# A change to a kernel

A Trainium2 kernel in Tile. Each change is traced through the code before it is run; then its result is given, and at the end why.

## The reference

~~~python
import numpy as np
import jax
import jax.numpy as jnp
def _softmax(x, axis=-1):
    return jax.nn.softmax(x, axis=axis)
def _gelu(x):
    return jax.nn.gelu(x, approximate=True)
def _silu(x):
    return jax.nn.silu(x)
def _sigmoid(x):
    return jax.nn.sigmoid(x)
def _layernorm(x, axis=-1, eps=1e-05):
    m = jnp.mean(x, axis=axis, keepdims=True)
    v = jnp.var(x, axis=axis, keepdims=True)
    return (x - m) / jnp.sqrt(v + eps)
def _scatter_add(tgt, idx, src, axis=0):
    return tgt.at[idx].add(src)
def _segment_sum(src, seg, n):
    return jax.ops.segment_sum(src, seg, n)
kernel_name = 'mk_gnn_resnorm_d1_gnn_r8_b32963'
def setup_inputs(seed: int=0):
    np.random.seed(seed)
    _w = jnp.asarray
    def _rec_inputs():
        import jax
        import jax.numpy as jnp
        _gk = jax.random.key(seed)
        x = -0.000202 + 1 * jax.random.normal(jax.random.fold_in(_gk, 1), (6250, 128), jnp.float32)
        src = jax.random.randint(jax.random.fold_in(_gk, 2), (100000,), 0, 6250, jnp.int32)
        dst = jax.random.randint(jax.random.fold_in(_gk, 3), (100000,), 0, 6250, jnp.int32)
        _o = jnp.argsort(dst, stable=True)
        src = src[_o]
        dst = dst[_o]
        edge_attr_4 = 0.000714719 + 1.00021 * jax.random.normal(jax.random.fold_in(_gk, 11), (100000, 4), jnp.float32)
        return (x, src, dst, edge_attr_4)
    x, src, dst, edge_attr_4 = _rec_inputs()
    def _L0_gnn_setup():
        import jax, jax.numpy as jnp
        import numpy as np
        N = 6250
        E = 100000
        H = 128
        ED = 4
        def layer_norm(x, g, b, eps=1e-05):
            mu = jnp.mean(x, axis=-1, keepdims=True)
            var = jnp.mean(jnp.square(x - mu), axis=-1, keepdims=True)
            return (x - mu) * jax.lax.rsqrt(var + eps) * g + b
        key = jax.random.key(seed)
        ks = jax.random.split(key, 12)
        def lin(k, fan_in, fan_out):
            bound = 1.0 / np.sqrt(fan_in)
            kw, kb = jax.random.split(k)
            W = jax.random.uniform(kw, (fan_in, fan_out), minval=-bound, maxval=bound, dtype=jnp.float32)
            b = jax.random.uniform(kb, (fan_out,), minval=-bound, maxval=bound, dtype=jnp.float32)
            return (W, b)
        node_features = jax.random.normal(ks[0], (N, H), dtype=jnp.float32)
        edge_index = jax.random.randint(ks[1], (2, E), 0, N, dtype=jnp.int32)
        edge_features = jax.random.normal(ks[2], (E, ED), dtype=jnp.float32)
        mW1, mb1 = lin(ks[3], 2 * H + ED, H)
        mW2, mb2 = lin(ks[4], H, H)
        uW1, ub1 = lin(ks[5], 2 * H, H)
        uW2, ub2 = lin(ks[6], H, H)
        ln_g = jnp.ones((H,), dtype=jnp.float32)
        ln_b = jnp.zeros((H,), dtype=jnp.float32)
        return {'node_features': node_features, 'edge_features': edge_features, 'mW1': mW1, 'mb1': mb1, 'mW2': mW2, 'mb2': mb2, 'uW1': uW1, 'ub1': ub1, 'uW2': uW2, 'ub2': ub2, 'ln_g': ln_g, 'ln_b': ln_b, 'edge_index': edge_index}
    _L0_gnn_all = _L0_gnn_setup()
    _L0_gnn_in = {k: v for k, v in _L0_gnn_all.items() if k in ('mW1', 'mb1', 'mW2', 'mb2', 'uW1', 'ub1', 'uW2', 'ub2', 'ln_g', 'ln_b')}
    del _L0_gnn_all
    return {'x': x, 'src': src, 'dst': dst, 'edge_attr_4': edge_attr_4, 'L0_gnn_mW1': _L0_gnn_in['mW1'], 'L0_gnn_mb1': _L0_gnn_in['mb1'], 'L0_gnn_mW2': _L0_gnn_in['mW2'], 'L0_gnn_mb2': _L0_gnn_in['mb2'], 'L0_gnn_uW1': _L0_gnn_in['uW1'], 'L0_gnn_ub1': _L0_gnn_in['ub1'], 'L0_gnn_uW2': _L0_gnn_in['uW2'], 'L0_gnn_ub2': _L0_gnn_in['ub2'], 'L0_gnn_ln_g': _L0_gnn_in['ln_g'], 'L0_gnn_ln_b': _L0_gnn_in['ln_b']}
def reference(x, src, dst, edge_attr_4, L0_gnn_mW1, L0_gnn_mb1, L0_gnn_mW2, L0_gnn_mb2, L0_gnn_uW1, L0_gnn_ub1, L0_gnn_uW2, L0_gnn_ub2, L0_gnn_ln_g, L0_gnn_ln_b):
    import jax
    import jax.numpy as jnp
    def _L0_gnn_ref(node_features, edge_features, mW1, mb1, mW2, mb2, uW1, ub1, uW2, ub2, ln_g, ln_b, edge_index):
        import jax, jax.numpy as jnp
        import numpy as np
        N = 6250
        E = 100000
        H = 128
        ED = 4
        def layer_norm(x, g, b, eps=1e-05):
            mu = jnp.mean(x, axis=-1, keepdims=True)
            var = jnp.mean(jnp.square(x - mu), axis=-1, keepdims=True)
            return (x - mu) * jax.lax.rsqrt(var + eps) * g + b
        src = edge_index[0]
        dst = edge_index[1]
        msg_in = jnp.concatenate([node_features[src], node_features[dst], edge_features], axis=1)
        h = jax.nn.silu(msg_in @ mW1 + mb1)
        messages = h @ mW2 + mb2
        aggregated = jax.ops.segment_sum(messages, dst, num_segments=N)
        upd_in = jnp.concatenate([node_features, aggregated], axis=1)
        u = jax.nn.silu(upd_in @ uW1 + ub1)
        updated = u @ uW2 + ub2
        return layer_norm(node_features + updated, ln_g, ln_b)
    edge_index = jnp.stack([src, dst])
    x = _layernorm(x + _L0_gnn_ref(x, edge_attr_4, L0_gnn_mW1, L0_gnn_mb1, L0_gnn_mW2, L0_gnn_mb2, L0_gnn_uW1, L0_gnn_ub1, L0_gnn_uW2, L0_gnn_ub2, L0_gnn_ln_g, L0_gnn_ln_b, edge_index), axis=-1)
    return x
~~~

## The kernel

This version passes the check below. Parts that the changes do not touch are left out, as marked.

~~~python
from contextlib import ExitStack
from bisect import bisect_right
from math import ceil, floor, prod, sqrt
import concourse.bass as bass
import concourse.tile as tile
from concourse import mybir
from concourse.masks import make_identity
from concourse._compat import with_exitstack
# ... lines 9 to 15 stand in the diff
ENG = mybir.EngineType
PSUM = bass.MemoryType.PSUM
DRAM = bass.MemoryType.DRAM
P = 128
EPS = 1e-5
IN_RANGE = "indices of nodes, which the reference takes to be in range"
@with_exitstack
def kernel_body(
    ctx: ExitStack,
    tc: tile.TileContext,
    x: bass.AP,
    src: bass.AP,
    dst: bass.AP,
    edge_attr: bass.AP,
    mW1: bass.AP,
    mb1: bass.AP,
    mW2: bass.AP,
    mb2: bass.AP,
    uW1: bass.AP,
    ub1: bass.AP,
    uW2: bass.AP,
    ub2: bass.AP,
    ln_g: bass.AP,
    ln_b: bass.AP,
    out: bass.AP,
):
    nc = tc.nc
    N, H = x.shape
    E, ED = edge_attr.shape
    assert H == P and mW1.shape[0] == 2 * H + ED
    NT = -(-N // P)
    NP = NT * P
    G = 8
    GE = G * P
    NG = -(-E // GE)
    assert NG <= P
    W = 80
    WS = 104
    NW = NP + W
    AW = 704
    K1 = W + ED
    RB = 14
    AHEAD = 4
    LEAD = 3
    PACE = 3.5
    NEAR = 2.5
    RAW = 5
    NM = 4
    NST = 3
    NC = 10
    EC = E // NC
    EQ = 80
    EJ = EC // EQ
    TI = -(-E // P)
    SQ = 112
    SK = NG * G // SQ
    assert NG % RB == 0 and EC * NC == E and EJ * EQ == EC and SQ * SK == NG * G
    BN = 4
    batches = [(BN * k, BN) for k in range(NT // BN - 1)]
    rest_t = NT - BN * len(batches)
    batches += [(NT - rest_t, rest_t - 2), (NT - 2, 2)]
    NB = len(batches)
    last = [G * k + G for k in range(NB - 2)] + [NG - 4, NG - 1]
    assert rest_t == 5 and last[NB - 3] == NG - 10
    Q0, QD, QN = 15, 4, 20
    by_sort = {Q0 + QD * q: q for q in range(QN)}
    listed = [g for g in range(NG) if g not in by_sort]
    GR = 4
    C = GE // GR
# ... lines 85 to 95 stand in the diff
        return listed.index(g)
    def stage_of(g):
        return next((j for j, l in enumerate(listed) if l >= g), len(listed))
    def x_stage(k):
        return stage_of(G * k - G - LEAD)
    def made_for(g):
        stage = stage_of(g) - 5 if g in by_sort else turn_of(g) - LEAD
        return max(k for k in range(NB) if k < 2 or x_stage(k) + 2 < stage)
    def ahead(g, n):
        i = listed.index(g) + n
        return listed[i] if i < len(listed) else NG
    def window(b, half):
        def edge(node, sign):
            q = node * GE / N
            return q + sign * (sqrt(16 * max(q - q * q / GE, 0.0) + SLACK) + 1.5)
        lo = max(floor(edge(b * P, -1)), half * HB)
        hi = min(ceil(edge(min(b * P + P - 1, N - 1), 1)) + 1, half * HB + HB)
        return lo, hi
    consts = ctx.enter_context(tc.tile_pool(name="consts", bufs=1))
    dram = ctx.enter_context(tc.tile_pool(name="dram", bufs=1, space=DRAM))
    def groups(n, g):
        return [(i, min(g, n - i)) for i in range(0, n, g)]
    def tiles_of(g):
        return min(G, TI - g * G)
    def batch_of(g):
        return next(k for k in range(NB) if g <= last[k])
    def bcast(name, row):
        t = consts.tile([P, H], F32, name=name)
        nc.sync.dma_start(t, row.rearrange("(o f) -> o f", o=1).to_broadcast([P, H]))
        return t
    work_at, product_at = [0], [None]
    def counted(ins, to, share=1.0):
        work_at.append(work_at[-1] + share * max(P, prod(to.shape[1:])))
        product_at.append(ins)
    def matmul(to, *operands, share=1.0, **flags):
        counted(nc.tensor.matmul(to, *operands, **flags), to, share)
    def transpose(to, *operands):
        counted(nc.tensor.transpose(to, *operands), to)
    edges = ExitStack()
    edges.enter_context(tc.manual_schedule())
    kept = edges.enter_context(tc.tile_pool(name="kept", bufs=1))
    gath = edges.enter_context(tc.tile_pool(name="gath", bufs=AHEAD + 2))
    work = edges.enter_context(tc.tile_pool(name="edge", bufs=2))
    node = edges.enter_context(tc.tile_pool(name="node", bufs=2))
    ps = edges.enter_context(tc.tile_pool(name="edge_ps", bufs=2, space=PSUM))
    ps1 = edges.enter_context(tc.tile_pool(name="one_ps", bufs=1, space=PSUM))
    start = ExitStack()
    first = start.enter_context(tc.tile_pool(name="first", bufs=1, side="right"))
    def wide():
        return ps.tile([P, G, P], F32, name="pre")
    def narrow():
        return ps1.tile([P, 2 * P], F32, name="pt")
    def bank():
        return ps1.tile([P, BN, P], F32, name="pn")
    src_l = first.tile([SQ, SK, P], I32, name="src_l")
    nf_e = E // P
    nc.sync.dma_start(src_l[:, 0, :], src[: SQ * P].rearrange("(p c) -> p c", c=P))
    nf = N // P
    w1 = consts.tile([P, 2, H], F32, name="w1")
    xs, xT = {}, {}
    def load_x(eng, k, pool, **kw):
        i0, n = batches[k]
        xs[k] = pool.tile([P, BN, H], F32, **kw)
        if i0 + n > nf:
            nc.vector.memset(xs[k][:, nf - i0, :], 0.0)
            eng.dma_start(xs[k][: N - nf * P, nf - i0, :], x[nf * P :])
        n = min(n, nf - i0)
        eng.dma_start(
            xs[k][:, :n, :], x[i0 * P : (i0 + n) * P].rearrange("(i p) c -> p i c", p=P)
        )
    def load_first(k):
        eng = nc.sync if k % 2 else nc.scalar
        if k < 2:
            load_x(eng, k, node, name="x", bufs=3)
        else:
            load_x(eng, k, first, name="xf", bufs=NX)
    load_first(0)
    load_first(1)
    nc.scalar.dma_start(w1, mW1[: 2 * H].rearrange("(s k) f -> k s f", k=P))
    NX = 8
# ... lines 176 to 179 left out
    w_row_i = first.tile([P, W], I32, name="w_row_i")
    nc.gpsimd.iota(w_row_i, pattern=[[1, W]], base=0, channel_multiplier=0)
    p_row_i = first.tile([P, G], I32, name="p_row_i")
# ... lines 183 to 185 left out
    src_0 = first.tile([SQ, P], F32, name="src_0")
# ... lines 187 to 210 left out
    floor_i = first.tile([1, NG], I32, name="floor_i")
    ceil_i = first.tile([1, (NB + 1) * G], I32, name="ceil_i")
# ... lines 213 to 218 left out
    pos_i = first.tile([R, C], I32, name="pos_i")
# ... lines 220 to 223 left out
    dst_l = first.tile([P, GE], I32, name="dst_l")
    full, rest = divmod(E, GE)
    low = full // 32 * 32
    if rest:
        nc.vector.memset(dst_l[low:NG], N)
    nc.sync.dma_start(dst_l[:low], dst[: low * GE].rearrange("(p j) -> p j", j=GE))
    for k in range(low, full):
# ... lines 231 to 239 left out
    A = kept.tile([P, NT, H], F32, name="A")
# ... lines 241 to 246 left out
    part_i = first.tile([P, 1], I32, name="part_i")
# ... lines 248 to 272 left out
    apart = first.tile([R, 1], F32, name="apart")
# ... lines 274 to 280 left out
    def lists_1():
        base_c = first.tile([NG, 1], F32, name="base_c")
        nc.vector.tensor_copy(base_c, dst_l[:, 0:1])
        rel_t = first.tile([P, GE], F32, name="rel_n")
# ... lines 285 to 291 left out
        for g in range(NG):
            k = made_for(g)
            usual = (g + G // 2) // G
            if k < usual and g >= G:
                nc.vector.memset(
                    ceil_i[:, g + G // 2 : g + G // 2 + 1],
                    sum(n for _, n in batches[: k + 1]) * P - W,
                )
    def lists_2():
# ... lines 301 to 311 left out
        base_f = first.tile([1, NG], F32, name="base_f")
        nc.vector.tensor_copy(base_f, to_row(parts["base_c"], NG))
        parts["base_f"] = base_f
    def lists_3():
# ... lines 316 to 319 left out
        off = first.tile([1, NG], F32, name="off")
# ... lines 321 to 323 left out
        lim = first.tile([1, NG], F32, name="lim")
# ... lines 325 to 327 left out
    def rest_of_sources():
        src_n = parts["src_n"] = first.tile([SQ, SK, P], F32, name="src_n")
# ... lines 330 to 337 left out
    def check_1():
        parts["far"] = first.tile([NG, 2], F32, name="far")
# ... lines 340 to 346 left out
    def check_3():
        off, lim = parts["off"], parts["lim"]
        worst = parts["worst"] = first.tile([1, 5], F32, name="worst")
# ... lines 350 to 363 left out
    turn = edges.enter_context(tc.tile_pool(name="turn", bufs=1))
# ... lines 365 to 370 left out
    def attribute_rows(c):
        t = turn.tile([EQ, ED, EJ], F32, name="ea_t")
        nc.scalar.copy(t, ea_l.pop(c).rearrange("q (j d) -> q d j", d=ED))
# ... lines 374 to 386 left out
    def turned_x(k, pt, pool, **kw):
# ... lines 388 to 391 left out
        nc.scalar.copy(xT[k][:, : n * P], pt[:, :n, :].rearrange("p i f -> p (i f)"))
# ... lines 393 to 405 left out
    def make_a(k, pm):
        i0, n = batches[k]
        product(k, 0, pm)
        nc.vector.tensor_copy(A[:, i0 : i0 + n], pm[:, :n])
        nc.sync.dma_start(by_node(tab_a)[:, i0 : i0 + n, :], A[:, i0 : i0 + n])
    def turned_first(k):
        pt = wide()
        if k < 2:
            turned_x(k, pt, node, name="xT", bufs=3)
        else:
            turned_x(k, pt, first, name="xT", bufs=2)
# ... lines 417 to 440 left out
    def fill_ends():
        zeros = first.tile([W, H], F32, name="zeros")
        nc.vector.memset(zeros, 0.0)
        nc.sync.dma_start(tab_b[NP:NW], zeros)
        pad = first.tile([ED, NG * GE - E], F32, name="pad")
# ... lines 446 to 469 left out
    def merged():
        pt = narrow()
        transpose(pt[:, :H], w2, ident)
        w2t = first.tile([P, H], F32, name="w2t")
        nc.scalar.copy(w2t, pt[:, :H])
        pw = narrow()
        matmul(pw[:, :H], w2t, u1[:, 1, :], start=True, stop=True)
        nc.scalar.copy(wc, pw[:, :H])
        pb = narrow()
        matmul(pb[0:1, :H], mb2_col, u1[:, 1, :], start=True, stop=True)
        nc.scalar.copy(bc_row, pb[0:1, :H])
# ... lines 481 to 495 left out
    def load_bases(g):
        for to, of, eng, top in ((bases, base_i, ENG.SP, NP), (offs, off_i, ENG.DVE, AW - W)):
            _, vals = nc.values_load_multi_w_load_instructions(
# ... lines 499 to 535 left out
    def turned_rows(g):
# ... lines 537 to 540 left out
        xg[g] = first.tile([P, G, P], F32, name="xg", bufs=2)
        nc.scalar.copy(xg[g], px)
# ... lines 543 to 587 left out
    def open_batch(k):
# ... lines 589 to 591 left out
        if k:
            width = batches[k - 1][1] * P
            c0 = AW - width
            nc.scalar.copy(acc[k][:, :c0], acc[k - 1][:, width:])
            nc.scalar.copy(deg[k][:, :c0], deg[k - 1][:, width:])
        nc.scalar.copy(acc[k][:, c0:], zero.to_broadcast([P, AW - c0]))
        nc.scalar.copy(deg[k][:, c0:], zero[0:1].to_broadcast([1, AW - c0]))
# ... lines 599 to 627 left out
    def node_u(k):
# ... lines 629 to 635 left out
        uT[k] = node.tile([P, BN, P], F32, name="uT", bufs=1)
        nc.scalar.activation(uT[k][:, :n].rearrange("p i f -> p (i f)"), p, AF.Silu, bias=ub1_col)
    def node_y(k):
        n = batches[k][1]
        u = uT.pop(k)
        py = bank()
# ... lines 642 to 644 left out
        y_sb[k] = node.tile([P, BN, H], F32, name="y", bufs=1)
# ... lines 646 to 655 left out
    def inverse(lo, hi, k=None):
        r = node.tile([P, 2, 2 * BN], F32, name="r")
        nc.scalar.activation(r[:, 0, lo:hi], var[:, lo:hi, 1], AF.Sqrt, bias=eps)
        if k is not None:
# ... lines 660 to 664 left out
        nc.vector.reciprocal(r[:, 0, lo:hi], r[:, 0, lo:hi])
        if hi > BN:
            nc.vector.scalar_tensor_tensor(
                r[:, 1, BN:hi], var[:, BN:hi, 0], -1.0, r[:, 0, BN:hi], op0=OP.mult, op1=OP.mult
            )
        return r
    def scaled(to, v, r, lo, n):
        for i in range(n):
            nc.scalar.activation(
# ... lines 674 to 676 left out
                bias=r[:, 1, lo + i : lo + i + 1],
                scale=r[:, 0, lo + i : lo + i + 1],
# ... lines 679 to 697 left out
    def node_stage(j):
# ... lines 699 to 709 left out
        for k in range(2, NB):
            if j == x_stage(k):
                load_x(nc.sync, k, node, name="x", bufs=3)
            if j == x_stage(k) + 1:
                turned_x(k, bank(), node, name="xT", bufs=3)
            if j == x_stage(k) + 2:
                make_b(k)
    def turned_lists():
        pt = selected()
        for f, of in enumerate((src_i, rel)):
            picked = first.tile([P, QN, G], F32, name="picked")
            nc.vector.tensor_copy(picked, of[:, Q0 : Q0 + QN * QD : QD, :])
# ... lines 722 to 729 left out
    def sort_steps():
# ... lines 731 to 734 left out
        sign = first.tile([R, 2 * LR - 1], F32, name="sign")
        keys = first.tile([R, 2, C], F32, name="keys")
# ... lines 737 to 742 left out
        def make():
# ... lines 744 to 749 left out
            bit = first.tile([R, LR], I32, name="bit")
# ... lines 751 to 760 left out
                rel_i, rel_i, P - 1, pos_i, op0=OP.bitwise_and, op1=OP.bitwise_or
            )
            nc.vector.scalar_tensor_tensor(
                natural.bitcast(I32), src_q, 18, rel_i,
                op0=OP.logical_shift_left, op1=OP.bitwise_or,
            )
            nc.vector.tensor_copy(keys[:, 0], natural)
        at = [0]
        def stage(d, turn, last):
            of = keys[:, at[0]]
            at[0] = 1 - at[0]
            to = natural if last else keys[:, at[0]]
            for u, op in ((0, OP.min), (1, OP.max)):
                nc.vector.tensor_tensor(cut(to, d, u), cut(of, d, 0), cut(of, d, 1, turn), op=op)
        def signed(s):
            nc.vector.tensor_scalar(natural, natural, sign[:, s : s + 1], None, op0=OP.mult)
        def across(x, turn):
            other = rel_q
            nc.vector.stream_shuffle(whole_q, whole, [p ^ x for p in range(32)])
            nc.vector.scalar_tensor_tensor(
                natural, other[:, ::-1] if turn else other, -1.0, natural, op0=OP.mult, op1=OP.max
            )
        def plain():
            nc.vector.tensor_scalar(keys[:, at[0]], natural, sign[:, 0:1], None, op0=OP.mult)
        todo = [make]
        for level in range(1, 11):
            if level > LC:
                x = (1 << (level - LC)) - 1
                plan = [(x, True, level - LC - 1)]
                plan += [(1 << k, False, k) for k in range(level - LC - 2, -1, -1)]
                s = None
                for x, turn, k in plan:
                    todo.append(lambda c=k if s is None else LR + k: signed(c))
                    s = k
                    todo.append(lambda x=x, turn=turn: across(x, turn))
                todo.append(plain)
            top = min(level, LC) - 1
            for d in range(top, -1, -1):
                turn = level <= LC and d == top and d > 0
                last = level >= LC and d == 0
                todo.append(lambda d=d, turn=turn, last=last: stage(d, turn, last))
        def spread():
            k = natural.bitcast(I32)
            U = dst_t[:R, : 4 * C].rearrange("r (f c) -> r f c", f=4)
            for f, (by, mask) in enumerate(((18, GE - 1), (10, P - 1), (7, G - 1), (0, P - 1))):
                nc.vector.tensor_scalar(
                    U[:, f, :], k, by, mask, op0=OP.logical_shift_right, op1=OP.bitwise_and
                )
            V = parts["rel_t"][:R].bitcast(F16)[:, : 4 * C].rearrange("r (f c) -> r f c", f=4)
            nc.vector.tensor_copy(V, U)
            nc.sync.dma_start(sd.rearrange("f (p c) -> p f c", c=C), V)
            nc.vector.tensor_copy(rel_q, U[:, 3])
        def turned_back():
            pt = narrow()
            for u in range(GT):
                transpose(pt[:, u * R : (u + 1) * R], rel_q[:, u * P : (u + 1) * P], ident[:R, :R])
            nc.vector.tensor_copy(
                rel_s.rearrange("c q (r u) -> c u (q r)", u=GT),
                pt[:, : GT * R].rearrange("c (u k) -> c u k", u=GT),
            )
        def distance():
            nc.vector.tensor_scalar(
                node_i, natural.bitcast(I32), 18, None, op0=OP.logical_shift_right
            )
            q = keys[:, 0]
            nc.vector.tensor_scalar(
                q, node_i, -float(GE), GE / N, op0=OP.add, op1=OP.mult
            )
            d = natural
            nc.vector.scalar_tensor_tensor(
                d, pos_i, -1.0 / P, q, op0=OP.mult, op1=OP.add
            )
            nc.vector.tensor_mul(d, d, d)
            s = rel_i.bitcast(F32)
            nc.vector.tensor_scalar(s, q, 16.0 / GE, -16.0, op0=OP.mult, op1=OP.add)
            nc.vector.tensor_mul(s, s, q)
            nc.vector.tensor_add(d, d, s)
            nc.vector.tensor_reduce(apart, d, AX.X, OP.max)
        return todo + [check_1, check_2, spread, distance, check_3, check_4], turned_back
    sel = []
# ... lines 841 to 847 stand in the diff
            "hT": lambda: pool.tile([P, HB], F32, name="hT", bufs=2),
        }
        t["Oc"] = pool.tile([P, GE], F32, name="Oc")
        t["st"] = pool.tile([P, GE], F32, name="st_s")
        t["mv"] = [pool.tile([P, H], F32, name=f"mv_s{k}") for k in range(2)]
        t["at"] = pool.tile([P, P], F32, name="at_s")
        nc.vector.memset(t["st"][S0 - 32 : S0], 0.0)
# ... lines 855 to 887 stand in the diff
        need_bases(g)
        now["sc", g] = t["sc"]()
        nc.sync.dma_start(
            now["sc", g], sd[0:2, cols].rearrange("(o f) e -> o f e", o=1).to_broadcast([P, 2, GE])
        )
        now["ar"] = t["ar"]()
        nc.sync.dma_start(now["ar"][:W], sd[3:4, cols].to_broadcast([W, GE]))
        nc.sync.dma_start(now["ar"][S0:], sd[2:3, cols].to_broadcast([P - S0, GE]))
        nc.sync.dma_start(
            t["at"][:, S0:],
            edge_attr[g * GE : (g + 1) * GE].rearrange("(c a) d -> c (a d)", a=G),
        )
        nc.sync.dma_start(t["mv"][q % 2][:W], tab_b[bass.ds(bases[g], W), :])
    def sorted_matrices(g):
        t = sel[0]
        nc.vector.tensor_scalar(
            t["st"][:W],
            now["ar"][:W],
            p_col[:W],
            0.0,
            op0=OP.is_equal,
            op1=OP.add,
            accum_out=deg_col(g),
        )
        nc.vector.tensor_scalar(t["Oc"], now["sc", g][:, 1], p_col, None, op0=OP.is_equal)
    def picks(g, c):
        half, r0 = c // 2, c % 2 * (G // 2)
        O = sel[0]["O"]()
        key = now["sc", g][:, 0, half * HB : (half + 1) * HB]
        for j in range(G // 2):
            r = r0 + j
            if j < 2:
                nc.vector.tensor_scalar(
                    O[:, j], key, p_rows[:, r : r + 1], None, op0=OP.is_equal
                )
            else:
                nc.scalar.activation(O[:, j], key, AF.Square, bias=p_less[:, r : r + 1])
        nc.scalar.activation(O[:, 2:], O[:, 2:], AF.Relu, bias=ones[:, 0:1], scale=-1.0)
        now[c] = O
    def selected():
        return ps1.tile([P, HB], F32, name="po")
    def attribute_part(half):
        t = sel[0]
        cols = slice(half * HB, (half + 1) * HB)
        px = bank().rearrange("p i f -> p (i f)")
        matmul(px, t["at"], t["Oc"][:, cols], start=True, stop=True)
        nc.vector.scalar_tensor_tensor(
            t["st"][S0:, cols], now["ar"][S0:, cols], part[S0:], px[S0:],
            op0=OP.is_equal, op1=OP.mult,
        )
    def begin_half(g, half):
        t = sel[0]
        now["po"] = selected()
        matmul(
            now["po"], t["mv"][by_sort[g] % 2], t["st"][:, half * HB : (half + 1) * HB], start=True, stop=False
        )
    def select(c):
        half, r0 = c // 2, c % 2 * (G // 2)
        O, po = now.pop(c), now["po"]
        todo = []
        for b in range(NT):
            if r0 <= b % G < r0 + G // 2:
                lo, hi = window(b, half)
# ... lines 951 to 962 stand in the diff
    def turned_hidden(g, half):
        if half == 0:
            h_s[g] = sel[0]["h"]()
        px = bank().rearrange("p i f -> p (i f)")
        hT = now.pop(("hT", half))
        for i in range(G // 2):
            transpose(px[:, i * P : (i + 1) * P], hT[:, i * P : (i + 1) * P], ident)
        nc.scalar.copy(
            h_s[g][:, half * G // 2 : (half + 1) * G // 2].rearrange("p i f -> p (i f)"), px
        )
    def sorted_oh(g):
        oh[g] = ohbuf[NST]
        nc.vector.tensor_tensor(
            oh[g][:, :, :W],
            w_row[:, None, :].to_broadcast([P, G, W]),
            rel_s[:, by_sort[g], :, None].to_broadcast([P, G, W]),
            op=OP.is_equal,
        )
    def sorted_ahead(j):
        for k in by_sort:
            if j == stage_of(k) - 5:
                load_sorted(k)
    def sorted_first(j):
        for k in by_sort:
            if stage_of(k) == j:
                turned_hidden(k, 1)
    def sorted_before(j):
        for k in by_sort:
            if stage_of(k) == j:
                add(k, sums(k))
        for k in by_sort:
            d = stage_of(k) - j
            if d == 4:
                attribute_part(0)
            if d == 3:
                begin_half(k, 0)
                select(0)
                select(1)
                sorted_hidden(0)
            if d == 2:
                turned_hidden(k, 0)
                begin_half(k, 1)
                select(2)
            if d == 1:
                select(3)
                sorted_hidden(1)
                sorted_oh(k)
    def sorted_behind(j):
        for k in by_sort:
            d = stage_of(k) - j
            if d == 4:
                attribute_part(1)
        for k in by_sort:
            d = stage_of(k) - j
            if d == 5:
                sorted_matrices(k)
            if d in (5, 4, 3, 2):
                picks(k, 5 - d)
    def tables():
        steps = []
        def b_first(k):
            make_b(k)
            destinations(k)
        stages = [lists_1, lists_2, lists_3, rest_of_sources]
        stages += [lambda k=k: b_first(k) for k in range(2)]
        pt = {0: turned_first(0)}
        for k in range(NB):
            if k + 1 < NB:
                pt[k + 1] = turned_first(k + 1)
                if 2 + NX <= k + 1 + NX < NB:
                    load_first(k + 1 + NX)
            make_a(k, pt.pop(k)[:, BN:])
            for step in fills[2 * k : 2 * k + 2]:
                step()
            if k == 4:
                attributes(0)
            if k == 6:
                attribute_rows(0)
            if k >= LISTS and k - LISTS < len(stages):
                stages[k - LISTS]()
            elif k >= LISTS:
                if not steps:
                    steps, turned_back = sort_steps()
                for step in steps[:3]:
                    step()
                steps = steps[3:]
        return steps, turned_back
    todo, turned_back = tables()
    tables_end = work_at[-1]
    open_batch(0)
    for g in range(2):
        load(g)
        matrices(g)
    load(2)
    for g in range(2):
        turned_rows(g)
    before_rows(0)
    hidden(0)
    for j, g in enumerate(listed):
        begun[g] = work_at[-1]
        if g == 2:
            weights()
        if g == 5:
            merged()
        if g == SORTED:
# ... lines 1068 to 1076 stand in the diff
                attributes(c)
            if j == at + 1:
                attribute_rows(c)
        sorted_ahead(j)
        sorted_first(j)
        if g + AHEAD >= RAW:
            fetch(ahead(g, AHEAD))
        if g + 2 < RAW:
# ... lines 1085 to 1092 stand in the diff
                step()
            todo = todo[n:]
        if g == last[NB - 2] + 1:
            node_y(NB - 2)
        before_rows(ahead(g, 1))
        if g == last[NB - 2] + 1:
            r = inverse(0, 2 * BN, NB - 2)
            node_z(NB - 2, r)
            node_o(NB - 3, r)
        hidden(ahead(g, 1))
        if g == NG - 1:
# ... lines 1104 to 1111 stand in the diff
        if g == last[NB - 2]:
            node_u(NB - 2)
    k = NB - 1
    n = batches[k][1]
    node_u(k)
    junk = node.tile([P, 1], F32, name="junk", bufs=1)
    nc.scalar.activation(junk, eps, AF.Sqrt)
    node_y(k)
    r = inverse(0, BN + batches[k - 1][1], k)
    node_z(k, r)
    node_o(k - 1, r)
    node_o(k, inverse(BN, BN + n))
    knots = [g for g in listed if g <= Q0 + 1 or g - 1 in by_sort or g > max(by_sort)]
    turns = [turn_of(g) for g in knots]
    for ins, g, i in paced:
        t = turn_of(g) + i / G
        t -= (PACE if g < NG - 2 else PACE - 1) + NEAR * max(0.0, 1 - (t - RAW - 1) / (2 * RAW))
        if g < RAW:
            until = tables_end * (G * g + i - 2) / (RAW * G - 2)
        else:
            k = bisect_right(turns, t) - 1
            share = (t - turns[k]) / (turns[k + 1] - turns[k])
            until = begun[knots[k]] + share * (begun[knots[k + 1]] - begun[knots[k]])
        tc.add_manual_dep(
            ins.ins,
            product_at[bisect_right(work_at, until) - 1].ins.name,
            mybir.DependencyInfo(mybir.DependencyClass.Sync, mybir.DependencyReason.DATA),
            reason="gathers go on with the products",
        )
    edges.close()
    ub2_b, g_b, b_b = late["ub2"], late["g"], late["b"]
    def update(pool, acc, deg, x_sb, xT):
        with ExitStack() as nodes:
            keep = nodes.enter_context(tc.tile_pool(name=f"keep{pool}", bufs=1))
            work = nodes.enter_context(tc.tile_pool(name=f"node{pool}", bufs=2))
            ps = nodes.enter_context(tc.tile_pool(name=f"node_ps{pool}", bufs=2, space=PSUM))
            y = keep.tile([P, NT, H], F32, name="y")
            mv = keep.tile([P, NT, 2], F32, name="mv")
            BG = 4
            def moments(dst_mv, v):
                st = work.tile([P, 6], F32, name="st")
                nc.vector.bn_stats(st, v)
                nc.vector.bn_aggr(dst_mv, st)
            for i0, n in groups(NT, BG):
                cols = slice(i0 * P, (i0 + n) * P)
                ps_a = ps.tile([P, BG * P], F32, name="ps_a")
                nc.tensor.matmul(ps_a[:, : n * P], w2, acc[:, cols], start=True, stop=False)
                nc.tensor.matmul(ps_a[:, : n * P], mb2_row, deg[:, cols], start=False, stop=True)
                aT = work.tile([P, BG * P], F32, name="aT")
                nc.vector.tensor_copy(aT[:, : n * P], ps_a[:, : n * P])
                ps_u = ps.tile([P, BG * P], F32, name="ps_u")
                nc.tensor.matmul(ps_u[:, : n * P], u1[:, 0, :], xT[:, cols], start=True, stop=False)
                nc.tensor.matmul(
                    ps_u[:, : n * P], u1[:, 1, :], aT[:, : n * P], start=False, stop=True
                )
                uT = work.tile([P, BG, P], F32, name="uT")
                nc.scalar.activation(
                    uT[:, :n].rearrange("p i f -> p (i f)"), ps_u[:, : n * P], AF.Silu, bias=ub1_col
                )
                ps_y = ps.tile([P, BG, H], F32, name="ps_y")
                for i in range(n):
                    nc.tensor.matmul(ps_y[:, i, :], uT[:, i, :], u2, start=True, stop=True)
                xu = work.tile([P, BG, H], F32, name="xu")
                nc.gpsimd.tensor_add(
                    xu[:, :n], x_sb[:, i0 : i0 + n, :], ub2_b[:, None, :].to_broadcast([P, n, H])
                )
                nc.vector.tensor_add(y[:, i0 : i0 + n, :], ps_y[:, :n], xu[:, :n])
                for i in range(n):
                    moments(mv[:, i0 + i, :], y[:, i0 + i, :])
            def inv_std(m, n):
                r = work.tile([P, 2, n], F32, name="r")
                nc.scalar.activation(r[:, 0, :], m[:, :, 1], AF.Sqrt, bias=eps)
                nc.vector.reciprocal(r[:, 0, :], r[:, 0, :])
                nc.vector.scalar_tensor_tensor(
                    r[:, 1, :], m[:, :, 0], -1.0, r[:, 0, :], op0=OP.mult, op1=OP.mult
                )
                return r
            def store(tile_, i0, n):
                m = min(i0 + n, nf) - i0
                if m > 0:
# ... lines 1192 to 1198 left out
            for i0, n in groups(NT, BO):
# ... lines 1200 to 1231 left out
    with tc.If(bad > 0):
        with tc.tile_pool(name="all", bufs=1) as whole:
            x_sb = whole.tile([P, NT, H], F32, name="x_sb")
# ... lines 1235 to 1244 left out
            with tc.tile_pool(name="turned", bufs=2, space=PSUM) as turned:
                for i in range(NT):
# ... lines 1247 to 1250 left out
def general(tc, tab_a, tab_b, src_i, rel, base_p, ea_d, p_col, ident, mW1, acc, deg):
    nc = tc.nc
    NP, H = tab_a.shape
    _, NG, G = src_i.shape
# ... lines 1255 to 1259 left out
    with ExitStack() as es:
        dram = es.enter_context(tc.tile_pool(name="g_dram", bufs=1, space=DRAM))
        keep = es.enter_context(tc.tile_pool(name="g_keep", bufs=1))
        ps = es.enter_context(tc.tile_pool(name="g_ps", bufs=1, space=PSUM))
# ... lines 1264 to 1319 left out
                before = keep.tile([P, P], F32, name="before")
# ... lines 1321 to 1377 left out
~~~

## The check

Each version is built for the chip and then run in the instruction-level simulator with its race detector on. The run must end, and the outputs must be finite and agree with the reference within bounds. A version can fail by a data race, a semaphore race, a deadlock, NaN or inf, wrong values, a read of memory that it has not written, or a refusal by the build. The simulator fills memory that was never written with NaN and refuses most reads of bytes that still belong to an earlier tile. Tile gives a tile its slot at its first write; tiles of one tag take their slots in the order in which the code first writes them, while other ready work may be reordered; a deadlock over slots is found when the kernel is built. The race detector takes semaphore waits and drains, with what follows from them, as order. Queue order serves between TensorE's matmuls and transposes, except in the row-tile case below; on another engine it does not order a compute instruction's write after an earlier compute instruction's read, whatever the distance. It also counts as data races, when nothing orders them, two engines on one PSUM bank and 32-partition quadrant, reads included; two matmuls from different row tiles of one tiling mode into one bank and quadrant; and two Pool instructions in which different Q7 cores both read or both write the same 16 partitions, the cores being counted from each operand's start partition. A wait on an engine's compute instruction covers its earlier compute instructions. Most reads of SBUF or PSUM bytes last written under another tensor's name are refused, padding included.

## Change 1, to the kernel above

~~~diff
--- before.py
+++ after.py
@@ -9,7 +9,6 @@
 F32 = mybir.dt.float32
 I32 = mybir.dt.int32
 F16 = mybir.dt.float16
-BF16 = mybir.dt.bfloat16
 AF = mybir.ActivationFunctionType
 OP = mybir.AluOpType
 AX = mybir.AxisListType
@@ -85,11 +84,10 @@
     GT = C // P
     R = QN * GR
     RS = -(-R // 32) * 32
-    SORTED = Q0 - 7
+    SORTED = Q0 - 5
     S0 = 96
     HB = GE // 2
     SLACK = 400.0
-    AC = NT // 4
     LISTS = 3
     assert RS <= P and W <= S0 and S0 + G * ED == P and listed[RAW] == RAW
     def turn_of(g):
@@ -841,7 +839,7 @@
     def prepare():
         pool = edges.enter_context(tc.tile_pool(name="sel", bufs=1, side="right"))
         t = {
-            "O": lambda: pool.tile([P, G // 2, HB], BF16, name="O", bufs=3),
+            "O": lambda: pool.tile([P, G // 2, HB], F32, name="O", bufs=3),
             "sc": lambda: pool.tile([P, 2, GE], F16, name="sc", bufs=2),
             "ar": lambda: pool.tile([P, GE], F16, name="ar"),
             "h": lambda: pool.tile([P, G, H], F32, name="h_s"),
@@ -855,33 +853,11 @@
         for m in t["mv"]:
             nc.vector.memset(m[S0 - 32 : S0], 0.0)
         nc.vector.memset(t["at"][:, :S0], 0.0)
-        t["low"] = pool.tile([P, NT, H], BF16, name="A_low")
-        t["first"] = pool.tile([P, AC + 1, 2, H], BF16, name="A_high")
         for i in range(G):
             for m in t["mv"]:
                 nc.sync.dma_start(m[S0 + ED * i : S0 + ED * i + ED], mW1[2 * H :])
         sel.append(t)
     now = {}
-    A_16 = A.rearrange("p i f -> p (i f)").bitcast(BF16).rearrange("p (i s f) -> p i s f", s=2, f=H)
-    def parts_of(b):
-        t = sel[0]
-        upper = t["first"][:, b] if b < AC + 1 else A_16[:, b - AC - 1]
-        return upper[:, 0], upper[:, 1], t["low"][:, b]
-    def piece(c):
-        b0 = c * AC + min(c, 1)
-        n = AC if c else AC + 1
-        upper = sel[0]["first"] if c == 0 else A_16[:, b0 - AC - 1 : b0 - 1]
-        return A[:, b0 : b0 + n], upper, sel[0]["low"][:, b0 : b0 + n]
-    def split_high(c):
-        a, upper, _ = piece(c)
-        nc.scalar.copy(upper[:, :, 0], a)
-    def split_middle(c):
-        a, upper, _ = piece(c)
-        nc.vector.tensor_sub(a, a, upper[:, :, 0])
-        nc.scalar.copy(upper[:, :, 1], a)
-    def split_low(c):
-        a, upper, low = piece(c)
-        nc.vector.tensor_sub(low, a, upper[:, :, 1])
     def load_sorted(g):
         t, q = sel[0], by_sort[g]
         cols = slice(q * GE, (q + 1) * GE)
@@ -951,12 +927,10 @@
                 if lo < hi:
                     todo.append((b, lo - half * HB, hi - half * HB))
         for i, (b, lo, hi) in enumerate(todo):
-            for a in parts_of(b):
-                last_one = c % 2 == 1 and i == len(todo) - 1 and a.tensor is sel[0]["low"].tensor
-                matmul(
-                    po[:, lo:hi], a, O[:, b % G - r0, lo:hi],
-                    start=False, stop=last_one, share=1 / 3,
-                )
+            matmul(
+                po[:, lo:hi], A[:, b, :], O[:, b % G - r0, lo:hi],
+                start=False, stop=c % 2 == 1 and i == len(todo) - 1,
+            )
     def sorted_hidden(half):
         now["hT", half] = sel[0]["hT"]()
         nc.scalar.activation(now["hT", half], now.pop("po"), AF.Silu)
@@ -1068,9 +1042,6 @@
             turned_back()
             start.close()
             prepare()
-        pieces = [g - SORTED] if 0 <= g - SORTED < 4 else []
-        for c in pieces:
-            split_high(c)
         for c in range(1, NC):
             at = stage_of(max(1, c * EC // GE - 9))
             if j == at:
@@ -1085,8 +1056,6 @@
             turned_rows(g + 2)
         load(ahead(g, LEAD))
         matrices(ahead(g, 2))
-        for c in pieces:
-            split_middle(c)
         if g < SORTED:
             n = -(-len(todo) // (SORTED - g))
             for step in todo[:n]:
@@ -1104,8 +1073,6 @@
             with_b(NB - 1)
             node_x(NB - 1)
         sorted_before(j)
-        for c in pieces:
-            split_low(c)
         add(g, sums(g))
         sorted_behind(j)
         node_stage(j)
~~~

### Trace

1. The hunks, in order.
 - `BF16` leaves the imports.
 - `SORTED` goes from `Q0 - 7` = 8 to `Q0 - 5` = 10, and `AC` goes.
 - Tag `O` in pool `sel` becomes F32, same shape and `bufs=3`.
 - Tiles `A_low` and `A_high` go, with `A_16`, `parts_of`, `piece` and the three split functions.
 - `select` issues one F32 matmul per window from `A[:, b, :]` into tag `po`, where three BF16 ones stood, with `share` 1 instead of 1/3.
 - The loop loses `pieces` and its three split loops.

2. Removed names. Printed uses of `BF16` are `O`, `A_low`, `A_high` and `A_16`. Three of them go and `O` is rewritten. Printed uses of `AC` are in `t["first"]`, `parts_of` and `piece`, all removed. `split_high`, `split_middle`, `split_low` and `pieces` are called only from removed lines. Left-out lines, such as those that make `ohbuf`, cannot be examined. No printed line keeps a dead name.

3. Does the later `SORTED` still run `prepare()` before its first user? `listed` drops 15, 19, 23 and so on, so `listed[10]` is 10 and the block runs at j = 10. `stage_of(15)` is the index of the first listed entry at or above 15, which is 16 at index 15. `sorted_ahead` calls `load_sorted(15)` when j == 15 - 5 = 10. In the loop body, `if g == SORTED:` stands above `sorted_ahead(j)`, so `sel[0]` exists when `t, q = sel[0], by_sort[g]` runs. The margin is zero stages, but the code order is right. `sorted_behind(10)` follows with `sorted_matrices(15)` and `picks(15, 0)`. No earlier stage touches `sel`: stage 9 has d = 6 for group 15, and no branch takes 6.

4. Are the sort steps done by then? `n = -(-len(todo) // (SORTED - g))` runs for g = 0 to 9. At g = 0 the divisor is 10, at g = 5 it is 5, at g = 9 it is 1, so the remainder empties. Division by zero cannot occur, since the guard is `g < SORTED`. `spread` writes `sd` by g = 9 and `load_sorted(15)` reads it at j = 10. That is a DRAM tile with a recorded write before the read, so Tile puts a semaphore wait there. The Trainium skill (DMA page) says that queue placement does not order a DMA reading what another wrote, and that the completion semaphore does. Tile's dependency tracking supplies exactly that.

5. `turned_back` moves from stage 8 to 10. It reads `rel_q` of pool `first`, last written in `spread`, and writes `rel_s`. The printed reader of `rel_s` is `sorted_oh`, called at d == 1, stage 14 for group 15. The write at 10 precedes it. `start.close()` then frees `first` later than before, and every user that ended before stage 8 ends before stage 10 too. Tile users of `first` between 8 and 10 can only gain from this. New tiles of `sel` wait for the releases of `first`, and those readers are all earlier in the program, so the SP queue does not wait on anything behind it.

6. Space on the right side. `O` grows from 4 * 512 * 2 * 3 = 12288 to 24576 bytes. `A_low` gives back 49 * 128 * 2 = 12544 bytes and `A_high` 13 * 2 * 128 * 2 = 6656. `sel` shrinks by 19200 - 12288 = 6912 bytes per partition, and no left-side pool grows. Space cannot newly fail.

7. Who writes `A[:, b, :]`? `make_a` writes `A[:, i0 : i0 + n]` for all k in `range(NB)` inside `tables()`. The batches are 11 of 4 tiles, then (44, 3) and (47, 2), covering 0 to 48. `window` loops `b in range(NT)`, also 0 to 48. Padding nodes of tile 48 come from `nc.vector.memset(xs[k][:, nf - i0, :], 0.0)` followed by the row load, so their rows are finite. The old code destroyed `A` in place through `a, a, upper` and the `A_16` overlay. With those removed, `A` keeps its F32 values. The first select is at d == 3, stage 12, far after `tables()`. `A` is read under its own name, so no alias question remains.

8. Is the matmul legal? The stationary operand is [128, 128] F32, the moving one is `O[:, b % G - r0, lo:hi]` F32 with at most `HB` = 512 columns, and the output is an F32 slice of one bank. `begin_half` already feeds F32 `mv` and `st` to the same bank, so the group no longer mixes dtypes. The index `b % G - r0` lies in 0 to 3 by the filter `r0 <= b % G < r0 + G // 2`. All operands start at partition 0.

9. Accumulation flags. `begin_half` has `start=True` over all 512 columns of `po`, which sets the bits of the whole bank; each later one has `start=False` and adds. The new `stop=c % 2 == 1 and i == len(todo) - 1` is true once per half, in `select(1)` or `select(3)`, on the final matmul. Before, it fell on the last `low` part of that same entry. `sorted_hidden` reads `po` after it. For half 0 the order at d == 3 is `begin_half`, `select(0)`, `select(1)`, `sorted_hidden(0)`. This closes.

10. Writers of `O` in F32. `tensor_scalar` with `is_equal` gives 0 or 1 for j < 2. For j = 2 and 3, `Square` of an F16 key plus `p_less` runs on the ScalarE, then `Relu` with scale -1 and bias one rewrites `O[:, 2:]`. Keys are at most 1023 (`GE - 1`), exact in F16, so unequal keys square to about 1 or more and the Relu gives about 0. The ScalarE page gives Square a budget of 1 ULP; a leak of 6e-8 without BF16 rounding would be harmless. All four `j` are written before the matmuls.

11. Slots of `O`. For groups 15 and 19 the stages are 15 and 18. Stage 13 holds picks 3 of group 15 and picks 0 of group 19 after `select(2)` has used its slot. Two are live and at most three are needed, and `now` keys 3 and 0 differ. At stage 14 `select(3)` comes before picks 1. No cycle over slots appears.

12. Precision: is F32 from `A` at least as good as three BF16 parts? The three parts reconstructed `A` to about 24 bits, and a product with a 0/1 selector is the same sum. Values do not degrade.

13. Pacing. `counted` appends to both lists together, so `product_at` stays aligned with `work_at`. One entry of full work replaces three of a third, so totals match and `bisect_right` picks an equal or earlier product. Moving `turned_back` shifts 2 * 128 units of work from stage 8 to stage 10. A gather of turn t waits for a product around `PACE` = 3.5 turns earlier, which needs only older gathers. `begun[knots[k]]` still exists for each listed g. No cycle follows.

14. Removed instructions on VectorE and ScalarE carried no explicit semaphore; Tile recomputes waits. The neighbours, such as `fetch` and `hidden`, do not read the split tiles.

15. Weighing. Every suspicion closes. The riskiest new access is the matmul read of `A[:, b, :]` in F32, closed by `nc.vector.tensor_copy(A[:, i0 : i0 + n], pm[:, :n])` over all batches; next is the zero-margin move of `prepare()`, closed by its place above `sorted_ahead(j)`. What remains is a use of `BF16` or `AC` in left-out lines. The forecast is a pass.

Verdict before the run: it passes the check (chance of passing: 88 in 100).

### Result

The version passed the check.

## Why change 1 passed

A near version produced NaN or inf:

~~~text
NonfiniteError: A_265 has 114 nan elements, 0.0579833984375%
~~~

From that version to this one (the hunks that bear on the fault; 4 others are left out):

~~~diff
--- before.py
+++ after.py
@@ -863,24 +859,4 @@
         sel.append(t)
     now = {}
-    A_16 = A.rearrange("p i f -> p (i f)").bitcast(BF16).rearrange("p (i s f) -> p i s f", s=2, f=H)
-    def parts_of(b):
-        t = sel[0]
-        upper = t["first"][:, b] if b < AC + 1 else A_16[:, b - AC - 1]
-        return upper[:, 0], upper[:, 1], t["low"][:, b]
-    def piece(c):
-        b0 = c * AC + min(c, 1)
-        n = AC if c else AC + 1
-        upper = sel[0]["first"] if c == 0 else A_16[:, b0 - AC - 1 : b0 - 1]
-        return A[:, b0 : b0 + n], upper, sel[0]["low"][:, b0 : b0 + n]
-    def split_high(c):
-        a, upper, _ = piece(c)
-        nc.scalar.copy(upper[:, :, 0], a)
-    def split_middle(c):
-        a, upper, _ = piece(c)
-        nc.vector.tensor_sub(a, a, upper[:, :, 0])
-        nc.scalar.copy(upper[:, :, 1], a)
-    def split_low(c):
-        a, upper, low = piece(c)
-        nc.vector.tensor_sub(low, a, upper[:, :, 1])
     def load_sorted(g):
         t, q = sel[0], by_sort[g]
@@ -952,10 +928,8 @@
                     todo.append((b, lo - half * HB, hi - half * HB))
         for i, (b, lo, hi) in enumerate(todo):
-            for a in parts_of(b):
-                last_one = c % 2 == 1 and i == len(todo) - 1 and a.tensor is sel[0]["low"].tensor
-                matmul(
-                    po[:, lo:hi], a, O[:, b % G - r0, lo:hi],
-                    start=False, stop=last_one, share=1 / 3,
-                )
+            matmul(
+                po[:, lo:hi], A[:, b, :], O[:, b % G - r0, lo:hi],
+                start=False, stop=c % 2 == 1 and i == len(todo) - 1,
+            )
     def sorted_hidden(half):
         now["hT", half] = sel[0]["hT"]()
@@ -1069,7 +1043,4 @@
             start.close()
             prepare()
-        pieces = {0: [0], 1: [1], 2: [2, 3]}.get(g - SORTED, [])
-        for c in pieces:
-            split_high(c)
         for c in range(1, NC):
             at = stage_of(max(1, c * EC // GE - 9))
@@ -1086,6 +1057,4 @@
         load(ahead(g, LEAD))
         matrices(ahead(g, 2))
-        for c in pieces:
-            split_middle(c)
         if g < SORTED:
             n = -(-len(todo) // (SORTED - g))
@@ -1105,6 +1074,4 @@
             node_x(NB - 1)
         sorted_before(j)
-        for c in pieces:
-            split_low(c)
         add(g, sums(g))
         sorted_behind(j)
~~~

Most at risk was the content of `A` that the selecting matmuls read. `product(k, 0, pm)` and the copy into `A[:, i0 : i0 + n]` write it for all 49 tiles in `tables()`. With the splits gone, no printed line overwrites it before `A[:, b, :]` is read.

The near version split `A` in place. `A_16[:, b0 - AC - 1 : b0 - 1]` puts piece 3's upper parts over `A` tiles 24 to 35, while piece 2's source is tiles 25 to 36. Its `2: [2, 3]` ran both pieces in one turn. `split_high(3)` therefore overwrote the first half of 11 of piece 2's tiles before `split_middle(2)` read them, and `split_middle(2)` overwrote those upper parts with F32 remainders. `split_middle(3)` then read halves of F32 words as BF16, and an arbitrary low half can be NaN.

The message fits: 114 at 0.0579833984375% means 196608 elements, which is 128 × 12 × 128, a piece of `AC` = 12 tiles. It names no instruction, so `split_middle(3)` is likely. The kernel before change 1 split one piece per turn, so piece 2 ended before piece 3 began. The deciding rule, that a source must be consumed before its bytes are reused, comes from the code.

On a chip. No chip run of this version is shown, and a pass in the simulator leaves that open.

The trace in hindsight. The forecast was right. Step 7 decided it: `A` is written for tiles 0 to 48 and the in-place overlay is gone. Step 3's zero margin also holds, since `prepare()` stands above `sorted_ahead(j)`.

One detail is false: step 7 says that `window` loops over `b in range(NT)`, but that loop stands in `select`, which calls `window(b, half)`; the range 0 to 48 holds. Step 6 recounts to 19200 bytes freed against 12288 added, and step 11's stages 15 and 18 hold.

Step 5 rested on left-out lines for the pools of `rel_q` and `rel_s`, step 10 for `p_rows` and `p_less`, step 14 for `fetch` and `hidden`, and step 4 for `sd`. The pass settles, for the check, step 15's doubt over `BF16` or `AC` in left-out lines, and the space and pacing doubts.

To carry over. When a kernel converts a buffer in place through a bitcast overlay, work out which source tiles each piece's output covers before two pieces share a turn. When the overlay is removed, check that the full-precision buffer is written over the whole range and is still intact at its read.
